# A change to a kernel

A Trainium2 kernel in raw Bass. Each change is traced through the code before it is run; then its result is given, and at the end why.

## The inputs

From the reference program:

~~~python
kernel_name = 'mk_seq_preln_d2_jaxref_r8_5db1d4'
~~~

The reference program's inputs, by name, type and shape:

~~~text
L0_attn_x: float32 [4, 512, 256]
L0_attn_Wq: float32 [256, 256]
L0_attn_bq: float32 [256]
L0_attn_Wkv: float32 [32, 256]
L0_attn_bkv: float32 [32]
L0_ffn_gate_w: float32 [2, 256]
L0_ffn_w_gate: float32 [2, 1024, 256]
L0_ffn_w_up: float32 [2, 1024, 256]
L0_ffn_w_down: float32 [2, 256, 1024]
L1_attn_W_xproj: float32 [48, 256]
L1_attn_W_dt: float32 [256, 32]
L1_attn_b_dt: float32 [256]
L1_attn_A_log: float32 [256, 8]
L1_attn_D_param: float32 [256]
L1_ffn_gate_w: float32 [64, 256]
L1_ffn_w_gate: float32 [64, 256, 176]
L1_ffn_w_up: float32 [64, 256, 176]
L1_ffn_w_down: float32 [64, 176, 256]
L1_ffn_sh_gate: float32 [352, 256]
L1_ffn_sh_up: float32 [352, 256]
L1_ffn_sh_down: float32 [256, 352]
~~~

## The kernel

This version passes the check below. Parts that the changes do not touch are left out, as marked.

~~~python
from contextlib import ExitStack
import concourse.bass as bass
from concourse import mybir
F32 = mybir.dt.float32
U32 = mybir.dt.uint32
I32 = mybir.dt.int32
ALU = mybir.AluOpType
ACT = mybir.ActivationFunctionType
AX = mybir.AxisListType.X
P = 128
B, L, D = 4, 512, 256
N = B * L
J = L // P
K = D // P
H, HD = 16, 16
QKV = D + 2 * HD
FF = 1024
HALF = FF // 512
S0 = J + 1
SLOTS = S0 * P
STEPS = S0 * HALF
NS = 8
R = D // 8
GROUP = 2
GROUPS = K * NS // GROUP
PER_CHUNK = GROUPS // K
# ... lines 27 to 45 left out
NEWTON = 3
LN = 3 * J + 3 + 3 * NEWTON
AT_DIFF, AT = 4, 9
RT_SEL, RT_DIFF, RT = J + 1, J + 2, J + 11
# ... lines 50 to 55 left out
ROUNDS = CAP // 8
RD = 2 * ROUNDS + 1
class Ring:
    def __init__(self, slots):
        self.slots, self.k, self.wide = slots, 0, False
    def next(self, uses=1):
        k = self.k
        self.free_at = k - (0 if self.wide else 1)
        self.wide = uses > 1
        self.k += uses
        return k % self.slots, k
    def so_far(self):
        return self.k
def wait_from_one(eng, sem, count):
    if not isinstance(count, int) or count > 0:
        eng.wait_ge(sem, count)
def wait_apart(eng, passed, *waits):
    for sem, value in waits:
        wait_from_one(eng, sem, value)
    if any(not isinstance(v, int) for _, v in waits):
        eng.sem_inc(passed, 1)
def build(nc, x, wq_t, bq, wkv_t, bkv, gate0, wg0_t, wu0_t, wd0_t, wx_t, wdt_t, b_dt, a_log, d_par,
          gate1_t, wgu1, wd1, shg_t, shu_t, shd_t, out):
    with ExitStack() as ctx:
        def sb(name, shape, dt=F32):
            return ctx.enter_context(nc.sbuf_tensor(name, shape, dt))
        def ps(name):
            return ctx.enter_context(nc.psum_tensor(name, [P, 512], F32))
        def sem(name):
            return ctx.enter_context(nc.semaphore(name))
        x_res = sb("x_res", [P, B * J, D])
        ident = sb("ident", [P, P])
        before_me = sb("before_me", [P, P])
        ones = sb("ones", [P, P])
        tok_local = sb("tok_local", [P, J])
        last_slot = sb("last_slot", [P, J])
        tok_value = sb("tok_value", [P, B * J])
        tile_thr = sb("tile_thr", [1, S0])
# ... lines 94 to 100 stand in the diff
        dn0 = big[:, 2 * K * 2 * FF:].rearrange("p (e c d) -> p e c d", e=2, c=8)
        front_sizes = dict(xn_f=J * D, front_t=K * S0 * P, xn_t=K * J * P, act_buf=4 * 512, mix=J * D, xs=S0 * D)
        front_area = sb("front_area", [P, sum(front_sizes.values())])
# ... lines 104 to 108 left out
        scan_sizes = dict(hs=HS_RING * GROUP * L, d_a=2 * GROUP * L, delta=K * L, sp_z=K * L, d_diag=K * P)
# ... lines 110 to 123 left out
        w_x = sb("w_x", [P, K, R + 2 * NS])
        w_dt = sb("w_dt", [R, D])
        bdt_col = sb("bdt_col", [P, K])
        a_col = sb("a_col", [P, K, NS])
# ... lines 128 to 140 left out
        xs_t = front_t.rearrange("p (k j t) -> p k j t", k=K, j=S0)
        act_buf = in_front["act_buf"]
        h0 = act_buf[:, 0:1024].rearrange("p (s f) -> p s f", s=2)
        h0_t = act_buf[:, 1024:2048].rearrange("p (s f) -> p s f", s=2)
# ... lines 145 to 154 stand in the diff
        qkv = xf[:, :, 0:QKV]
        back_t = sb("back_t", [P, K, J, P])
# ... lines 157 to 163 stand in the diff
        delta = in_scan["delta"].rearrange("p (c l) -> p c l", c=K)
        d_a = in_scan["d_a"].rearrange("p (i n l) -> p i n l", i=2, n=GROUP)
        hs = in_scan["hs"].rearrange("p (i n l) -> p i n l", i=HS_RING, n=GROUP)
# ... lines 167 to 176 left out
        work = sb("work", [CAP, CAP + L])
# ... lines 178 to 180 left out
        idx_get, idx_put = (att_s[:].rearrange("p r n -> p (r n)")[:, n:n + PAIRS].bitcast(U32)
# ... lines 182 to 200 left out
        turn_ps = [ps("turn_ps0"), ps("turn_ps1")]
        ssm_ps = ps("ssm_ps")
        misc_ps = ps("misc_ps")
# ... lines 204 to 210 stand in the diff
        part_rows = nc.dram_tensor("part_rows", (PART_ROWS, D), F32).ap()
        part_of = part_rows[0:PER_TOKEN * N, :].rearrange("(i p r) d -> i p (r d)", p=P, r=PER_TOKEN)[:, :, D:D + part_size]
        x_loaded = [sem(f"x_loaded{b}") for b in range(B)]
        w_attn_loaded = sem("w_attn_loaded")
        w_ffn_loaded = sem("w_ffn_loaded")
        w_ssm_loaded = sem("w_ssm_loaded")
        w_tail_loaded = sem("w_tail_loaded")
        pool_consts = sem("pool_consts")
# ... lines 219 to 224 stand in the diff
        misc_moved = sem("misc_moved")
        gap_ready = sem("gap_ready")
# ... lines 227 to 232 left out
        ln_steps = [sem(f"ln_steps{i}") for i in range(4)]
        attn_steps = sem("attn_steps")
        attn_exp = sem("attn_exp")
# ... lines 236 to 242 stand in the diff
        x_after_ffn = sem("x_after_ffn")
        bc_stored = sem("bc_stored")
# ... lines 245 to 262 left out
        table_stored = sem("table_stored")
# ... lines 264 to 279 left out
        part_loaded = [sem(f"part_loaded{i}") for i in range(TILES)]
        parts_summed = sem("parts_summed")
# ... lines 282 to 305 stand in the diff
        def in_stage(uses, name, s):
            if uses is MISCS and name == "ffn":
                return 1 if s >= 3 and s % HALF == 1 else 0
            return 0 if name == "ffn" and s == 0 else uses.get(name, 0)
# ... lines 310 to 328 stand in the diff
        block = ctx.enter_context(nc.Block())
        @block.sync
        def _(sp):
            _, misc, _, _ = rings()
            def row(v, n):
                return v.rearrange("(o n) -> o n", o=1).broadcast_to([P, n])
            xv = x.rearrange("(t p) d -> p t d", p=P)
# ... lines 336 to 343 stand in the diff
                for g, w in ((0, wg0_t), (1, wu0_t)):
                    sp.dma_start(gu0[:, e, :, g, :], w[e].rearrange("(k p) f -> p k f", p=P)
                                 ).then_inc(w_ffn_loaded, 16)
                sp.dma_start(dn0[:, e, :, :], wd0_t[e].rearrange("(c p) d -> p c d", p=P)).then_inc(w_ffn_loaded, 16)
            for b in range(1, B):
# ... lines 349 to 357 left out
            sp.dma_start(w_shd[:, 0:2, :], shd_t[0:256, :].rearrange("(c p) d -> p c d", p=P)).then_inc(w_tail_loaded, 16)
            sp.dma_start(w_shd[0:SH_ROWS[2], 2, :], shd_t[256:FSH, :]).then_inc(w_tail_loaded, 16)
# ... lines 360 to 366 stand in the diff
                sp.dma_start(ysorted_dram.rearrange("(s p) d -> p s d", p=P), xs).then_inc(ys_stored, 16)
            def ssm_proj(b, _):
                _, use = misc.next(1 + K)
                wait_apart(sp, passed["sp"], (misc_moved, use + 1))
                sp.dma_start(bc_dram, x_dbl[R:R + 2 * NS, :]).then_inc(bc_stored, 16)
                wait_apart(sp, passed["sp"], (bc_stored, (b + 1) * 16))
                wait_apart(sp, passed["sp"], (hc_ready, b * GROUPS))
                sp.dma_start(bc[:].rearrange("p n l -> p (n l)"),
                             bc_dram.rearrange("(o n) l -> o (n l)", o=1).broadcast_to([P, 2 * NS * L])
                             ).then_inc(bc_loaded, 16)
            def places(b, _):
                wait_apart(sp, passed["sp"], (scores_copied, b + 1))
                sp.dma_start(table[0:N, :].rearrange("(b j p) d -> p b j d", b=B, p=P)[:, b, :, :],
                             xf[:]).then_inc(table_stored, 16)
            def ssm_exp(b, _):
                for j in range(J):
                    sp.dma_start(part_of[b * J + j].rearrange("p (r d) -> p r d", r=TOPK),
                                 zeros[:, 0:D].unsqueeze(1).broadcast_to([P, TOPK, D])).then_inc(parts_clear, 16)
            def weights(p):
                if p < AHEAD_IN_BIG:
                    sp.wait_ge(y_copied, B * S0)
                elif p < AHEAD_EARLY:
                    sp.wait_ge(x_after_ffn, B * J)
                elif p < RING - 1:
                    sp.wait_ge(group_summed, B * GROUPS)
                elif p < RING:
                    sp.wait_ge(hc_ready, B * GROUPS)
# ... lines 394 to 397 left out
            def weights_ahead(b, _):
                for p in range(AHEAD_EARLY):
                    weights(p)
            def weights_more(b, _):
# ... lines 402 to 404 left out
            run(sp, dict(ffn_load=ffn_load, ffn_out=ffn_out, ssm_proj=ssm_proj, ssm_exp=ssm_exp, places=places,
                         weights_ahead=weights_ahead, weights_more=weights_more),
                [(misc, MISCS, ("ssm_proj",))])
# ... lines 408 to 415 left out
        def _(pool):
            nc.gpsimd.memset(zeros[:], 0.0).then_inc(pool_consts, 1)
            nc.gpsimd.memset(ones[:], 1.0).then_inc(pool_consts, 1)
# ... lines 419 to 422 left out
            nc.gpsimd.affine_select(out=before_me[:], in_=ones[:], compare_op=ALU.is_gt, fill=0.0, base=0,
                                    pattern=[[1, P]], channel_multiplier=-1).then_inc(pool_consts, 1)
            for dst, pattern, base, mult in ((tok_local[:], [[P, J]], 0, 1),
                                             (last_slot[:], [[-P, J]], SLOTS - 1, -1),
                                             (tok_value[:], [[-PER_TOKEN * L, B], [TOPK - PER_TOKEN * P, J]],
                                              PER_TOKEN * N, -PER_TOKEN),
                                             (tile_thr[:], [[-P, S0]], L, 0),
# ... lines 430 to 452 stand in the diff
            def fetch(p):
                pool.indirect_dma_start(xg[p % ROW_RING], None, table,
                                        bass.IndirectOffsetOnAxis(idx_get[:, p:p + 1], 0)
# ... lines 456 to 461 stand in the diff
                    fetch(p)
            run(pool, dict(route_slots=route_slots, ffn_out=ffn_out, gates=gates, tables=tables))
            for p in range(PAIRS):
                pool.wait_ge(yo_halves, 2 * (p + 1))
                pool.indirect_dma_start(part_rows, bass.IndirectOffsetOnAxis(idx_put[:, p:p + 1], 0),
# ... lines 467 to 470 left out
        def _(pe):
            turn, misc, gu, _ = rings()
            expert_of, gu_use, h_use = {}, {}, {}
            def transposes(blocks, *ready):
                slot, use = turn.next()
                wait_apart(pe, passed["pe"], (turn_moved, use - 1), *ready)
# ... lines 477 to 484 left out
            def attn_turn(b, _):
                if b == 0:
                    pe.wait_ge(pool_consts, 10)
                    pe.wait_ge(w_attn_loaded, 16 * 5)
                pe.wait_ge(ln_steps[0], (b + 1) * LN)
                turn_tiles(xn_f, J)
            def attn_qkv(b, j):
                _, use = misc.next()
# ... lines 493 to 499 stand in the diff
                _, use = misc.next()
                wait_from_one(pe, misc_moved, use)
                pe.matmul(misc_ps[:, 0:J], before_me[:], rt[:, 6, 0:J], start=True, stop=True)
                pe.matmul(misc_ps[:, J:2 * J], ones[:], rt[:, 6, 0:J], start=True, stop=True).then_inc(misc_filled, 1)
            def ffn_in(b, _):
                if b == 0:
# ... lines 506 to 512 stand in the diff
                j, half = s // HALF, s % HALF
                slot, use = gu.next()
                gu_use[s] = use
                wait_from_one(pe, gu_used, gu.free_at)
                for g, bank in ((0, gate_ps[slot]), (1, up_ps[slot])):
                    for k in range(K):
                        mm = pe.matmul(bank[:], xs_t[:, k, j, :],
                                       gu0[:, expert_of[j], k, g, half * 512:(half + 1) * 512],
# ... lines 521 to 526 left out
            def down(b, j):
                _, use = misc.next()
                pe.wait_ge(turn_moved, h_use[j * HALF + HALF - 1] + 1)
                wait_apart(pe, passed["pe"], (misc_moved, use))
                for half in range(HALF):
                    for c in range(4):
                        mm = pe.matmul(misc_ps[:, 0:D], h0_t[:, half, c * P:(c + 1) * P],
                                       dn0[:, expert_of[j], half * 4 + c, :],
                                       start=(half == 0 and c == 0), stop=(half == HALF - 1 and c == 3))
                mm.then_inc(misc_filled, 1)
            def ffn(b, s):
# ... lines 538 to 542 left out
            def ffn_tail(b, _):
                turn_h(b, STEPS - 1)
                down(b, S0 - 1)
            def ssm_in(b, _):
                pe.wait_ge(w_ssm_loaded, 16 * 5)
                pe.wait_ge(ln_steps[2], (b + 1) * LN)
                turn_tiles(xn_s, J)
            def ssm_proj(b, _):
                _, use = misc.next()
                pe.wait_ge(misc_moved, use)
                for k in range(K):
                    mm = pe.matmul(misc_ps[0:R + 2 * NS, :], w_x[:, k, :], y_fm[:, k, :],
                                   start=(k == 0), stop=(k == K - 1))
                mm.then_inc(misc_filled, 1)
                for c in range(K):
                    _, use = misc.next()
                    pe.wait_ge(misc_moved, use)
                    pe.matmul(misc_ps[:], w_dt[:, c * P:(c + 1) * P], x_dbl[0:R, :], start=True, stop=True
                              ).then_inc(misc_filled, 1)
            def sum_states(b, g):
                c = g // PER_CHUNK
                if b == 0 and g == 0:
                    pe.wait_ge(diag_ready, K)
                if g % PER_CHUNK == 0:
                    wait_from_one(pe, y_moved, b * K + c)
                    pe.matmul(ssm_ps[:], d_diag[:, c, :], y_fm[:, c, :], start=True, stop=False)
                pe.wait_ge(hc_ready, b * GROUPS + g + 1)
                for n in range(GROUP):
                    mm = pe.matmul(ssm_ps[:], ident[:], hs[:, g % HS_RING, n, :], start=False,
# ... lines 572 to 580 stand in the diff
                for j0 in range(0, J, 2):
                    transposes([((jj * K + c) * P, P, P, y_fm[:, c, (j0 + jj) * P:(j0 + jj + 1) * P])
                                for jj in range(2) for c in range(K)])
            def gates_in(b, _):
                pe.wait_ge(w_tail_loaded, 16 * 5)
                pe.wait_ge(ln_steps[3], (b + 1) * LN)
                turn_tiles(xf, J)
            def gates(b, _):
                _, use = misc.next()
                pe.wait_ge(misc_moved, use)
                for j in range(J):
                    for k in range(K):
                        mm = pe.matmul(misc_ps[:, j * E:(j + 1) * E], gate_t[:, k, j, :], w_g1[:, k, :],
                                       start=(k == 0), stop=(k == K - 1))
                mm.then_inc(misc_filled, 1)
            def places(b, _):
                transposes([(j * P, P, E, marked[:, j, 0:E]) for j in range(J)], (top_steps, (b + 1) * TOP))
            def shared_mm(b, m):
                rows = SH_ROWS[m]
                slot, use = gu.next(2 if m == 2 else 1)
# ... lines 601 to 610 left out
            def shared_out(b, h):
                pe.wait_ge(gu_used, shared_used[b])
                _, use = misc.next()
                pe.wait_ge(misc_moved, use)
# ... lines 615 to 620 left out
            def tables(b, _):
# ... lines 622 to 624 left out
            run(pe, dict(attn_turn=attn_turn, attn_qkv=attn_qkv, route_slots=route_slots, ffn_in=ffn_in, ffn=ffn,
                         ffn_tail=ffn_tail, ssm_in=ssm_in, ssm_proj=ssm_proj, ssm=ssm, ssm_skip=ssm_skip,
                         ssm_out=ssm_out, gates_in=gates_in, gates=gates, places=places, shared_mm=shared_mm, shared_out=shared_out, tables=tables))
# ... lines 628 to 680 left out
        def _(act):
            act.preload_act_table_set("exp_and_others")
            turn, misc, gu, _ = rings()
            def move_turned(out_ap, of_bank):
                slot, use = turn.next()
                act.wait_ge(turn_filled, use + 1)
                nc.scalar.copy(out_ap, of_bank(turn_ps[slot])).then_inc(turn_moved, 1)
# ... lines 688 to 692 left out
            def attn_turn(b, _):
                move_tiles(xn_attn_t, J)
            def attn_qkv(b, j):
# ... lines 696 to 702 stand in the diff
                    act.sem_inc(qkv_copied, 1)
            def attn_score(b, _):
                act.wait_ge(attn_steps, b * AT + AT_DIFF)
                nc.scalar.activation(att_s[:, 3, :], att_s[:, 2, :], ACT.Exp, scale=HD ** -0.5).then_inc(attn_exp, 1)
            def route_gate(b, _):
                act.wait_ge(route_steps, b * RT + RT_DIFF)
                nc.scalar.activation(rt[:, 3, 0:J], rt[:, 2, 0:J], ACT.Exp).then_inc(route_exp, 1)
            def ffn_in(b, _):
                move_tiles(xs_t, S0)
            def half_tanh(rows, uses):
                slot, use = gu.next(uses)
                act.wait_ge(gu_filled, use + uses)
# ... lines 715 to 719 left out
            def move_y(b, j):
                _, use = misc.next()
                act.wait_ge(misc_filled, use + 1)
                nc.scalar.copy(xs[:, j, :], misc_ps[:, 0:D]).then_inc(misc_moved, 1)
                act.wait_ge(misc_moved, use + 1)
                act.sem_inc(y_copied, 1)
            def ffn(b, s):
# ... lines 727 to 731 left out
            def ffn_tail(b, _):
                move_h(STEPS - 1)
                move_y(b, S0 - 1)
            def ssm_in(b, _):
# ... lines 736 to 738 left out
                move_tiles(back_t, J)
            def ssm_proj(b, _):
# ... lines 741 to 747 stand in the diff
                    act.wait_ge(misc_filled, use + 1)
                    nc.scalar.activation(sp_z[:, c, :], misc_ps[:], ACT.Identity, bias=bdt_col[:, c:c + 1]
                                         ).then_inc(misc_moved, 1)
                act.wait_ge(misc_moved, use + 1)
                act.sem_inc(z_copied, 1)
            def ssm_exp(b, _):
# ... lines 754 to 761 left out
            def ssm_delta(b, _):
# ... lines 763 to 767 left out
            def ssm(b, g):
                c, n0 = g // (NS // GROUP), g % (NS // GROUP) * GROUP
                if g == 0:
# ... lines 771 to 777 stand in the diff
                    nc.scalar.activation(d_a[:, g % 2, n, 1:L], delta[:, c, 1:L], ACT.Exp,
                                         scale=a_col[:, c, n0 + n:n0 + n + 1]).then_inc(da_ready, 1)
            def move_sum(b, c):
                act.wait_ge(group_summed, b * GROUPS + (c + 1) * PER_CHUNK)
                nc.scalar.copy(y_fm[:, c, :], ssm_ps[:]).then_inc(y_moved, 1)
            def ssm_skip(b, _):
                move_sum(b, K - 1)
            def gates_in(b, _):
                move_tiles(gate_t, J)
            def gates(b, _):
                _, use = misc.next()
                act.wait_ge(misc_moved, use + 1)
                nc.scalar.activation(sc[:], sc[:], ACT.Exp).then_inc(gate_exp, 1)
            def places(b, _):
                wait_from_one(act, round_steps, b * RD)
                act.wait_ge(dve_consts, 4)
                move_turned(work[:, CAP:CAP + L], lambda bank: bank[0:E, :])
            def shared_mm(b, m):
                half_tanh(SH_ROWS[m], 2 if m == 2 else 1)
            def tables(b, _):
                move_turned(ids_t, lambda bank: bank[:, 0:E])
            run(act, dict(attn_turn=attn_turn, attn_qkv=attn_qkv, attn_score=attn_score, route_gate=route_gate, ffn_in=ffn_in, ffn=ffn,
                          ffn_tail=ffn_tail, ssm_in=ssm_in, ssm_proj=ssm_proj, ssm_exp=ssm_exp, ssm_delta=ssm_delta, ssm=ssm,
                          ssm_skip=ssm_skip, gates_in=gates_in, gates=gates, places=places, shared_mm=shared_mm,
                          tables=tables),
                [(misc, MISCS, ("attn_qkv", "ssm_proj", "gates", "ffn", "ffn_tail")), (turn, TURNS, ("attn_turn", "ffn_in", "ffn", "ffn_tail", "ssm_in", "gates_in", "places", "tables"))])
            def move_rows(p):
                act.wait_ge(xg_turned, p + 1)
                nc.scalar.copy(xg_t[:, p % 2, :, :], turn_ps[0][:, 0:K * P].rearrange("p (k t) -> p k t", k=K)
# ... lines 807 to 827 left out
        def _(dve):
            turn, misc, gu, silu_ring = rings()
            tt, ts, stt = nc.vector.tensor_tensor, nc.vector.tensor_scalar, nc.vector.scalar_tensor_tensor
            reduce, recip = nc.vector.tensor_reduce, nc.vector.reciprocal
            def wide(ap, n):
                return ap.unsqueeze(2).broadcast_to([P, ap.shape[1], n])
            def norm(n, b, dst):
# ... lines 835 to 837 left out
                wait_apart(dve, passed["dve"], (s, b * LN + J))
                for j in range(J):
                    nc.vector.bn_aggr(mv[:, j, :], ln_st[n][:, j, :]).then_inc(s, 1)
                dve.wait_ge(s, b * LN + 2 * J)
                ts(w[:, 0, :], mv[:, :, 1], EPS, None, ALU.add).then_inc(s, 1)
                dve.wait_ge(s, b * LN + 2 * J + 1)
                v, t, r = (w[:, row, :] for row in range(3))
                ts(t.bitcast(I32), v.bitcast(I32), 1, None, ALU.logical_shift_right).then_inc(s, 1)
                dve.wait_ge(s, b * LN + 2 * J + 2)
                ts(r.bitcast(I32), t.bitcast(I32), -1.0, float(HALF_EXPONENT), ALU.mult, ALU.add).then_inc(s, 1)
                for step in range(NEWTON):
                    dve.wait_ge(s, b * LN + 2 * J + 3 + 3 * step)
                    tt(t, r, r, ALU.mult).then_inc(s, 1)
                    dve.wait_ge(s, b * LN + 2 * J + 4 + 3 * step)
                    stt(out=t, in0=t, scalar=-0.5, in1=v, op0=ALU.mult, op1=ALU.mult).then_inc(s, 1)
                    dve.wait_ge(s, b * LN + 2 * J + 5 + 3 * step)
                    stt(out=r, in0=t, scalar=1.5, in1=r, op0=ALU.add, op1=ALU.mult).then_inc(s, 1)
                dve.wait_ge(s, b * LN + 2 * J + 3 + 3 * NEWTON)
# ... lines 856 to 858 left out
            def attn_in(b, _):
# ... lines 860 to 869 left out
            def attn_score(b, _):
# ... lines 871 to 873 left out
                tt(w4, q4, k4, ALU.mult).then_inc(attn_steps, 1)
                dve.wait_ge(attn_steps, b * AT + 1)
                reduce(score, mix.rearrange("p j (h d) -> p (j h) d", h=H), AX, ALU.add).then_inc(attn_steps, 1)
                dve.wait_ge(attn_steps, b * AT + 2)
                reduce(best, score.unsqueeze(2), AX, ALU.max).then_inc(attn_steps, 1)
                dve.wait_ge(attn_steps, b * AT + 3)
                tt(diff, score, best, ALU.subtract).then_inc(attn_steps, 1)
            def attn_add(b, _):
                v4 = qkv[:, :, D + HD:QKV].unsqueeze(2).broadcast_to([P, J, H, HD])
                dve.wait_ge(attn_exp, b + 1)
                reduce(den, ex.unsqueeze(2), AX, ALU.add).then_inc(attn_steps, 1)
                dve.wait_ge(attn_steps, b * AT + 5)
                recip(rec, den).then_inc(attn_steps, 1)
                dve.wait_ge(attn_steps, b * AT + 6)
                tt(prob, ex, rec, ALU.mult).then_inc(attn_steps, 1)
                dve.wait_ge(attn_steps, b * AT + 7)
                tt(w4, v4, prob.rearrange("p (j h) -> p j h", j=J).unsqueeze(3).broadcast_to([P, J, H, HD]),
                   ALU.mult).then_inc(attn_steps, 1)
                dve.wait_ge(attn_steps, b * AT + 8)
                xb = x_res[:, bass.ds(b * J, J), :]
                tt(xb, xb, mix, ALU.add).then_inc(attn_steps, 1)
                wait_apart(dve, passed["dve"], (attn_steps, (b + 1) * AT))
            def route_gate(b, _):
                norm(1, b, xn_f)
                dve.wait_ge(ln_steps[1], (b + 1) * LN)
                s = route_steps
                if b == 0:
                    dve.wait_ge(w_attn_loaded, 16 * 5)
                    tt(g0_row[:, 1, :], g0_row[:, 1, :], g0_row[:, 0, :], ALU.subtract).then_inc(gap_ready, 1)
                    dve.wait_ge(gap_ready, 1)
                gap = rt[:, 0, 0:J]
                for j in range(J):
                    nc.vector.tensor_tensor_reduce(out=mix[:, j, :], in0=xn_f[:, j, :], in1=g0_row[:, 1, :],
                                                   scale=1.0, scalar=0.0, op0=ALU.mult, op1=ALU.add,
                                                   accum_out=rt[:, 0, j:j + 1]).then_inc(s, 1)
                dve.wait_ge(s, b * RT + J)
                ts(rt[:, 6, 0:J], gap, 0.0, None, ALU.is_gt).then_inc(s, 1)
                stt(out=rt[:, 2, 0:J], in0=gap, scalar=-1.0, in1=gap, op0=ALU.mult, op1=ALU.min).then_inc(s, 1)
            def route_slots(b, _):
                s = route_steps
# ... lines 914 to 920 stand in the diff
                dve.wait_ge(misc_moved, use + 1)
                nc.vector.tensor_tensor_scan(rt[:, 8, 0:J], ones[:, 0:J], rt[:, 7, J:2 * J], 0.0,
                                             ALU.mult, ALU.add).then_inc(s, 1)
                tt(rt[:, 9, 0:J], rt[:, 7, 0:J], rt[:, 7, J:2 * J], ALU.subtract).then_inc(s, 1)
                tt(rt[:, 10, 0:J], rt[:, 6, 0:J], last_slot[:], ALU.mult).then_inc(s, 1)
                dve.wait_ge(s, b * RT + J + 7)
                tt(rt[:, 11, 0:J], rt[:, 9, 0:J], rt[:, 8, 0:J], ALU.add).then_inc(s, 1)
# ... lines 928 to 935 stand in the diff
                dve.wait_ge(tanh_ready, n + 1)
                s = sig[0:rows, slot, :]
                stt(out=s, in0=s, scalar=1.0, in1=gate_ps[slot][0:rows, :], op0=ALU.add, op1=ALU.mult
                    ).then_inc(silu_steps, 1)
                dve.wait_ge(silu_steps, n + 1)
                w = 512 // uses
# ... lines 942 to 960 stand in the diff
                wait_from_one(dve, group_summed, b * GROUPS)
                norm(2, b, xn_s)
            def ssm_proj(b, _):
                if b == 0:
                    dve.wait_ge(a_ready, 1)
                    for c in range(K):
                        ts(d_diag[:, c, :], ident[:], d_col[:, c:c + 1], None, ALU.mult).then_inc(diag_ready, 1)
                    ts(a_col[:], a_col[:], -1.0, None, ALU.mult).then_inc(a_ready, 1)
            def ssm_delta(b, _):
                s, done = z_steps, b * ZS
                dve.wait_ge(sp_funcs, b * SF + 3)
                stt(out=delta, in0=soft_t, scalar=1.0, in1=delta, op0=ALU.add, op1=ALU.mult).then_inc(s, 1)
                dve.wait_ge(sp_funcs, b * SF + 4)
                stt(out=soft_t, in0=soft_t, scalar=3.0, in1=sp_e, op0=ALU.add, op1=ALU.mult).then_inc(s, 1)
                for i, square in enumerate((soft_s0, soft_s1)):
                    dve.wait_ge(sp_funcs, b * SF + 5 + i)
                    dve.wait_ge(s, done + 2 + i)
                    stt(out=soft_t, in0=square, scalar=SOFT_ADD[i], in1=soft_t, op0=ALU.add, op1=ALU.mult
                        ).then_inc(s, 1)
                dve.wait_ge(s, done + 4)
                stt(out=delta, in0=sp_z, scalar=0.0, in1=soft_t, op0=ALU.max, op1=ALU.add).then_inc(s, 1)
            def ssm(b, g):
                c, n0 = g // PER_CHUNK, g % PER_CHUNK * GROUP
                flat = "p n l -> p (n l)"
                buf, at = hs[:, g % HS_RING, :, :], b * GROUPS + g
                if g == 0:
                    dve.wait_ge(bc_loaded, (b + 1) * 16)
                if n0 == 0:
                    dve.wait_ge(z_steps, (b + 1) * ZS)
                    tt(sp_z[:, c, :], delta[:, c, :], y_fm[:, c, :], ALU.mult).then_inc(du_ready, 1)
# ... lines 991 to 996 left out
                nc.vector.tensor_tensor_scan(buf.rearrange(flat), d_a[:, g % 2, :, :].rearrange(flat),
                                             buf.rearrange(flat), 0.0, ALU.mult, ALU.add).then_inc(scanned, 1)
                dve.wait_ge(scanned, at + 1)
                tt(buf, buf, bc[:, NS + n0:NS + n0 + GROUP, :], ALU.mult).then_inc(hc_ready, 1)
            def ssm_out(b, _):
                for j0 in range(0, J, 2):
# ... lines 1003 to 1005 left out
                    tt(xb, xb, turn_ps[slot][:].rearrange("p (j d) -> p j d", j=2), ALU.add).then_inc(x_after_ssm, 1)
                wait_apart(dve, passed["dve"], (x_after_ssm, (b + 1) * (J // 2)))
                dve.sem_inc(turn_moved, J // 2)
            def gates_in(b, _):
                wait_apart(dve, passed["dve"], (table_stored, b * 16))
                norm(3, b, xf)
            def gates(b, _):
# ... lines 1013 to 1018 left out
                tt(sc[:], lg, wide(sc_s[:, 0, :], E), ALU.subtract).then_inc(misc_moved, 1)
                dve.wait_ge(gate_exp, b + 1)
                reduce(sc_s[:, 1, :], sc[:], AX, ALU.add).then_inc(s, 1)
                dve.wait_ge(s, b * GT + 2)
                recip(sc_s[:, 2, :], sc_s[:, 1, :]).then_inc(s, 1)
                dve.wait_ge(s, b * GT + 3)
                wait_from_one(dve, scores_copied, b)
                tt(sc66[:, :, 0:E], sc[:], wide(sc_s[:, 2, :], E), ALU.mult).then_inc(s, 1)
                wait_apart(dve, passed["dve"], (s, (b + 1) * GT))
            def places(b, _):
# ... lines 1029 to 1036 left out
                wait_apart(dve, passed["dve"], (s, b * TOP + J + 2))
# ... lines 1038 to 1041 left out
                ts(chosen[:], marked[:, :, 0:E], -3.0, None, ALU.is_equal).then_inc(s, 1)
# ... lines 1043 to 1047 left out
                stt(out=nth[:], in0=nth[:], scalar=-1.0, in1=wide(tok_value[:, bass.ds(b * J, J)], E),
                    op0=ALU.mult, op1=ALU.add).then_inc(s, 1)
                dve.wait_ge(s, b * TOP + 2 * J + 5)
                tt(marked[:, :, 0:E], nth[:], chosen[:], ALU.mult).then_inc(s, 1)
            values_turned = {}
            def rounds(b, m):
# ... lines 1054 to 1056 left out
                first, last = m * ROUNDS // 3, (m + 1) * ROUNDS // 3
# ... lines 1058 to 1066 left out
            def shared(b, m):
                silu(SH_ROWS[m], hsh_t[0:SH_ROWS[m], m, :], 2 if m == 2 else 1)
            def shared_out(b, h):
                _, use = misc.next()
                dve.wait_ge(misc_filled, use + 1)
                xb = x_res[:, bass.ds(b * J + 2 * h, 2), :]
                tt(xb, xb, misc_ps[:].rearrange("p (j d) -> p j d", j=2), ALU.add).then_inc(misc_moved, 1)
# ... lines 1074 to 1079 left out
            def tables(b, _):
                stt(out=ids_z, in0=keep[:], scalar=0.0, in1=slot_no[:], op0=ALU.is_equal, op1=ALU.mult
                    ).then_inc(ids_steps, 1)
                dve.wait_ge(ids_steps, 1)
                for half in range(2):
                    stt(out=ids[:, half, :], in0=ids_z, scalar=float(PER_TOKEN * N), in1=keep[:], op0=ALU.add, op1=ALU.subtract
                        ).then_inc(ids_steps, 1)
                turn.next()
                dve.wait_ge(turn_moved, turn.so_far())
                by_pair = ids_t.rearrange("p (n e) -> p n e", e=2)
                for e in range(2):
                    rows = slice(e * CAP, (e + 1) * CAP)
                    nc.vector.tensor_copy(idx_put[rows, :], by_pair[rows, :, e]).then_inc(ids_steps, 1)
# ... lines 1093 to 1099 stand in the diff
                [(turn, TURNS, ("ssm_out", "tables")),
                 (misc, MISCS, ("route_slots", "gates", "shared_out"))])
            def weigh(p):
# ... lines 1103 to 1105 left out
                for e in range(2):
                    rows = slice(e * CAP, (e + 1) * CAP)
                    col = D + e + 2 * p
                    ts(yo[rows, at_yo, :], y_ps[par][rows, 0:D], xg[slot][rows, col:col + 1], None,
                       ALU.mult).then_inc(yo_halves, 1)
            def pair(p):
# ... lines 1112 to 1114 left out
                stt(out=s, in0=s, scalar=1.0, in1=gate_ps[par][:, 0:F1], op0=ALU.add, op1=ALU.mult
                    ).then_inc(silu1_steps, 1)
                dve.wait_ge(silu1_steps, p + 1)
                stt(out=h1[:, par, :], in0=s, scalar=0.5, in1=gate_ps[par][:, F1:FSH], op0=ALU.mult, op1=ALU.mult
# ... lines 1119 to 1125 left out
            for i in range(0, TILES, 2):
                part, xt = parts[i + 1], x_res[:, i + 1, :]
                dve.wait_ge(part_loaded[i + 1], 16)
                tt(part[:, 0:half], part[:, 0:half], part[:, half:2 * half], ALU.add).then_inc(part_steps, 1)
                dve.wait_ge(part_steps, 3 * (i // 2) + 1)
                tt(part[:, 0:D], part[:, 0:D], part[:, D:2 * D], ALU.add).then_inc(part_steps, 1)
                tt(xt, xt, part[:, 2 * D:3 * D], ALU.add).then_inc(part_steps, 1)
                dve.wait_ge(part_steps, 3 * (i // 2) + 3)
                tt(xt, xt, part[:, 0:D], ALU.add).then_inc(out_ready, 1)
                dve.wait_ge(parts_summed, i // 2 + 1)
                tt(x_res[:, i, :], x_res[:, i, :], sum_ps[i], ALU.add).then_inc(out_ready, 1)
# ... lines 1137 to 1167 left out
~~~

## The check

Each version is built for the chip and then run in the instruction-level simulator with its race detector on. The run must end, and the outputs must be finite and agree with the reference within bounds. A version can fail by a data race, a semaphore race, a deadlock, NaN or inf, wrong values, a read of memory that it has not written, or a refusal by the build. The simulator fills memory that was never written with NaN and refuses most reads of bytes that still belong to an earlier tile. The race detector takes semaphore waits and drains, with what follows from them, as order. Queue order serves between TensorE's matmuls and transposes, except in the row-tile case below; on another engine it does not order a compute instruction's write after an earlier compute instruction's read, whatever the distance. It also counts as data races, when nothing orders them, two engines on one PSUM bank and 32-partition quadrant, reads included; two matmuls from different row tiles of one tiling mode into one bank and quadrant; and two Pool instructions in which different Q7 cores both read or both write the same 16 partitions, the cores being counted from each operand's start partition. A wait on an engine's compute instruction covers its earlier compute instructions. Most reads of SBUF or PSUM bytes last written under another tensor's name are refused, padding included.

## Change 1, to the kernel above

~~~diff
--- before.py
+++ after.py
@@ -94,7 +94,6 @@
         slot_no = sb("slot_no", [E, CAP])
         zeros = sb("zeros", [P, XW])
         w_qkv = sb("w_qkv", [P, K, QKV])
-        b_qkv = sb("b_qkv", [P, QKV])
         g0_row = sb("g0_row", [P, 2, D])
         big = sb("big", [P, 2 * K * 2 * FF + 2 * 8 * D])
         gu0 = big[:, 0:2 * K * 2 * FF].rearrange("p (e k g f) -> p e k g f", e=2, k=K, g=2)
@@ -145,10 +144,9 @@
         att_s = sb("att_s", [P, 7, J * H])
         mix = in_front["mix"].rearrange("p (j d) -> p j d", j=J)
         rt = sb("rt", [P, 13, 2 * J])
-        rt_ex = sb("rt_ex", [1, S0], I32)
-        slot_new = sb("slot_new", [P, J], U32)
-        slot_idx = sb("slot_idx", [P, J], U32)
-        slot_w = sb("slot_w", [P, J])
+        rt_ex = sb("rt_ex", [1, B, S0], I32)
+        slot_idx = sb("slot_idx", [P, B, J], U32)
+        slot_w = sb("slot_w", [P, B, J])
         xs = in_front["xs"].rearrange("p (s d) -> p s d", s=S0)
         sig = sb("sig", [P, 2, 512])
         xf = sb("xf", [P, J, XW])
@@ -157,7 +155,9 @@
         y_fm = back_t[:].rearrange("p k j t -> p k (j t)")
         gate_t = sb("gate_t", [P, K, J, P])
         gate_fm = gate_t[:].rearrange("p k j t -> p k (j t)")
-        x_dbl = sb("x_dbl", [R + 2 * NS, L])
+        x_dbl_area = sb("x_dbl", [P, L])
+        x_dbl = x_dbl_area[0:R + 2 * NS, :]
+        b_qkv = x_dbl_area[64:65, 0:QKV]
         bc = sb("bc", [P, 2 * NS, L])
         sp_z = in_scan["sp_z"].rearrange("p (c l) -> p c l", c=K)
         hsh_t = sb("hsh_t", [P, 3, L])
@@ -204,7 +204,7 @@
         y_ps = [ssm_ps, misc_ps]
         banks = (*gate_ps, *up_ps, *turn_ps, ssm_ps, misc_ps)
         sum_ps = {i: banks[i // 2][:, 0:D] for i in range(0, TILES, 2)}
-        sorted_dram = nc.dram_tensor("sorted_dram", (SLOTS, D), F32).ap()
+        sorted_dram = [nc.dram_tensor(f"sorted_dram{b}", (SLOTS, D), F32).ap() for b in range(B)]
         ysorted_dram = nc.dram_tensor("ysorted_dram", (SLOTS, D), F32).ap()
         bc_dram = nc.dram_tensor("bc_dram", (2 * NS, L), F32).ap()
         table = nc.dram_tensor("table", (TABLE_ROWS, XW), F32).ap()
@@ -219,6 +219,7 @@
         dve_consts = sem("dve_consts")
         a_ready = sem("a_ready")
         scratch_clear = sem("scratch_clear")
+        sorted_clear = [sem(f"sorted_clear{b}") for b in range(B)]
         turn_filled = sem("turn_filled")
         turn_moved = sem("turn_moved")
         misc_filled = sem("misc_filled")
@@ -236,7 +237,6 @@
         route_steps = sem("route_steps")
         route_exp = sem("route_exp")
         rows_sorted = sem("rows_sorted")
-        slot_kept = sem("slot_kept")
         sorted_loaded = sem("sorted_loaded")
         ys_stored = sem("ys_stored")
         yt_loaded = sem("yt_loaded")
@@ -282,24 +282,35 @@
         part_steps = sem("part_steps")
         out_ready = sem("out_ready")
         passed = {e: sem(f"passed_{e}") for e in ("sp", "pool", "pe", "dve")}
-        order = [("F", "ffn_in"), ("B", "ssm_in"), ("B", "ssm_proj"), ("G", "gates_in"), ("B", "ssm_exp"),
-                 ("F", "ffn", 0), ("A", "attn_in"), ("G", "gates"), ("B", "ssm_delta"), ("F", "ffn", 1),
-                 ("A", "attn_turn"), ("G", "places"), ("B", "ssm", 0), ("A", "attn_qkv", 0), ("F", "ffn", 2),
-                 ("A", "attn_qkv", 1), ("G", "rounds", 0), ("B", "ssm", 1), ("F", "ffn", 3),
-                 ("A", "attn_qkv", 2), ("G", "rounds", 1), ("F", "ffn", 4), ("A", "attn_qkv", 3), ("B", "ssm", 2),
-                 ("F", "ffn", 5), ("A", "attn_score"), ("G", "rounds", 2), ("F", "ffn", 6), ("B", "ssm", 3),
-                 ("A", "attn_add"), ("F", "ffn", 7), ("A", "route_gate"), ("F", "ffn", 8), ("B", "ssm", 4),
-                 ("F", "ffn", 9), ("A", "route_slots"), ("G", "shared_mm", 0), ("F", "ffn_tail"),
-                 ("G", "shared", 0), ("B", "ssm", 5), ("G", "shared_mm", 1), ("G", "shared", 1), ("B", "ssm", 6),
-                 ("G", "shared_mm", 2), ("G", "shared", 2), ("W", "weights_ahead"), ("B", "ssm", 7),
-                 ("F", "ffn_out"), ("A", "ffn_load"), ("G", "shared_out", 0), ("B", "ssm_skip"), ("W", "weights_more"), ("B", "ssm_out"),
-                 ("N", "ssm_norm"), ("G", "shared_out", 1),
-                 ("L", "gates_in"), ("L", "gates"), ("L", "places"), ("L", "rounds", 0), ("L", "rounds", 1),
-                 ("L", "rounds", 2), ("L", "shared_mm", 0), ("L", "shared_mm", 1), ("L", "tables"),
-                 ("L", "shared", 0), ("L", "shared", 1), ("L", "shared_mm", 2), ("L", "shared", 2),
-                 ("L", "shared_out", 0), ("L", "shared_out", 1)]
+        def attention(b):
+            return [("attn_in", b), ("attn_turn", b), ("attn_qkv", b, 0), ("attn_qkv", b, 1), ("attn_qkv", b, 2),
+                    ("attn_qkv", b, 3), ("attn_score", b), ("attn_add", b), ("route_gate", b), ("route_slots", b)]
+        first = [*attention(0), ("ffn_load", 0), ("ffn_in", 0)]
+        others = [*attention(1), *attention(2), *attention(3)]
+        for i in range(STEPS):
+            first += [("ffn", 0, i), *others[3 * i:3 * i + 3]]
+        first += [("ffn_tail", 0), ("ffn_out", 0), ("ffn_load", 1), ("ssm_norm", 0)]
+        streams = [("F", "ffn_in"), ("F", "ffn", 0), ("B", "ssm_in"), ("B", "ssm_proj"), ("G", "gates_in"),
+                   ("B", "ssm_exp"), ("F", "ffn", 1), ("G", "gates"), ("B", "ssm_delta"), ("F", "ffn", 2),
+                   ("G", "places"), ("B", "ssm", 0), ("F", "ffn", 3), ("B", "ssm", 1), ("F", "ffn", 4),
+                   ("G", "rounds", 0), ("B", "ssm", 2), ("F", "ffn", 5), ("B", "ssm", 3), ("F", "ffn", 6),
+                   ("G", "rounds", 1), ("B", "ssm", 4), ("F", "ffn", 7), ("F", "ffn", 8), ("B", "ssm", 5),
+                   ("F", "ffn", 9), ("G", "rounds", 2), ("F", "ffn_tail"), ("B", "ssm", 6), ("W", "weights_ahead"),
+                   ("G", "shared_mm", 0), ("G", "shared", 0), ("B", "ssm", 7), ("G", "shared_mm", 1),
+                   ("G", "shared", 1), ("F", "ffn_out"), ("G", "shared_mm", 2), ("F", "ffn_load"), ("F", "ssm_norm"),
+                   ("G", "shared", 2), ("B", "ssm_skip"), ("W", "weights_more"), ("B", "ssm_out"),
+                   ("G", "shared_out", 0), ("G", "shared_out", 1)]
+        last = [("gates_in",), ("gates",), ("places",), ("rounds", 0), ("rounds", 1), ("rounds", 2), ("shared_mm", 0),
+                ("shared_mm", 1), ("tables",), ("shared", 0), ("shared", 1), ("shared_mm", 2), ("shared", 2),
+                ("shared_out", 0), ("shared_out", 1)]
+        def turn_of(b):
+            batch = {"F": b + 1, "B": b, "G": b - 1, "W": b}
+            there = {"F": b + 1 < B, "B": True, "G": b > 0, "W": b == B - 1}
+            return [(name, batch[side] + (name == "ffn_load"), *part) for side, name, *part in streams
+                    if there[side] and not (name == "ffn_load" and b + 2 == B)]
+        order = [*first, *(stage for b in range(B) for stage in turn_of(b)),
+                 *((name, B - 1, *part) for name, *part in last)]
         order = [(*stage, 0)[0:3] for stage in order]
-        AHEAD = {"A": 2, "F": 1, "B": 0, "W": 0, "G": -1, "L": -1, "N": 1}
         TURNS = dict(attn_turn=2, ffn_in=3, ffn=1, ffn_tail=1, ssm_in=2, ssm_out=2, gates_in=2, places=1,
                      tables=1)
         MISCS = dict(attn_qkv=1, route_slots=1, ssm_proj=1 + K, gates=1, shared_out=1, ffn=1, ffn_tail=1)
@@ -310,19 +321,12 @@
         def rings():
             return Ring(2), Ring(1), Ring(2), Ring(1)
         def run(eng, stages, skips=()):
-            def turn_of(batch, sides):
-                for side, name, s in order:
-                    if side not in sides:
-                        continue
-                    for ring, uses, mine in skips:
-                        if name not in mine and in_stage(uses, name, s):
-                            ring.next(uses[name])
-                    if name in stages:
-                        stages[name](batch + AHEAD[side], s)
-            batches = {"A": range(B), "F": range(B), "B": range(B), "W": [B - 1], "G": range(B - 1), "L": [B - 1],
-                       "N": range(B)}
-            for turn_no in range(-2, B + 1):
-                turn_of(turn_no, [side for side in AHEAD if turn_no + AHEAD[side] in batches[side]])
+            for name, batch, s in order:
+                for ring, uses, mine in skips:
+                    if name not in mine and in_stage(uses, name, s):
+                        ring.next(uses[name])
+                if name in stages:
+                    stages[name](batch, s)
         def run_pairs(part):
             for p in range(PAIRS):
                 part(p)
@@ -336,8 +340,8 @@
             sp.dma_start(x_res[:, 0:J, :], xv[:, 0:J, :]).then_inc(x_loaded[0], 16)
             sp.dma_start(w_qkv[:, :, 0:D], wq_t.rearrange("(k p) n -> p k n", p=P)).then_inc(w_attn_loaded, 16)
             sp.dma_start(w_qkv[:, :, D:QKV], wkv_t.rearrange("(k p) n -> p k n", p=P)).then_inc(w_attn_loaded, 16)
-            sp.dma_start(b_qkv[:, 0:D], row(bq, D)).then_inc(w_attn_loaded, 16)
-            sp.dma_start(b_qkv[:, D:QKV], row(bkv, 2 * HD)).then_inc(w_attn_loaded, 16)
+            sp.dma_start(b_qkv[:, 0:D], bq.rearrange("(o n) -> o n", o=1)).then_inc(w_attn_loaded, 16)
+            sp.dma_start(b_qkv[:, D:QKV], bkv.rearrange("(o n) -> o n", o=1)).then_inc(w_attn_loaded, 16)
             sp.dma_start(g0_row[:].rearrange("p e d -> p (e d)"),
                          row(gate0.rearrange("e d -> (e d)"), 2 * D)).then_inc(w_attn_loaded, 16)
             for e in range(2):
@@ -360,7 +364,7 @@
             def ffn_load(b, _):
                 wait_apart(sp, passed["sp"], (rows_sorted, (b + 1) * 16 * J))
                 wait_apart(sp, passed["sp"], (x_after_ffn, b * J))
-                sp.dma_start(xs, sorted_dram.rearrange("(s p) d -> p s d", p=P)).then_inc(sorted_loaded, 16)
+                sp.dma_start(xs, sorted_dram[b].rearrange("(s p) d -> p s d", p=P)).then_inc(sorted_loaded, 16)
             def ffn_out(b, _):
                 wait_apart(sp, passed["sp"], (y_copied, (b + 1) * S0))
                 wait_apart(sp, passed["sp"], (yt_loaded, b * 16 * J))
@@ -430,23 +434,23 @@
                                              (slot_no[:], [[1, CAP]], 0, CAP)):
                 nc.gpsimd.iota(dst, pattern, base=base, channel_multiplier=mult,
                                allow_small_or_imprecise_dtypes=True).then_inc(pool_consts, 1)
-            pool.dma_start(sorted_dram.rearrange("(s p) d -> p s d", p=P),
-                           zeros[:, 0:D].unsqueeze(1).broadcast_to([P, S0, D])).then_inc(scratch_clear, 16)
+            for b in range(B):
+                pool.dma_start(sorted_dram[b].rearrange("(s p) d -> p s d", p=P),
+                               zeros[:, 0:D].unsqueeze(1).broadcast_to([P, S0, D])).then_inc(sorted_clear[b], 16)
             empty_rows = table[N:TABLE_ROWS, :].rearrange("(a p) d -> p a d", p=P)
             pool.dma_start(empty_rows, zeros[:].unsqueeze(1).broadcast_to(empty_rows.shape)
                            ).then_inc(scratch_clear, 16)
-            pool.wait_ge(scratch_clear, 32)
             def route_slots(b, _):
-                wait_apart(pool, passed["pool"], (ln_steps[1], (b + 1) * LN), (route_steps, (b + 1) * RT),
-                           (sorted_loaded, b * 16))
+                wait_apart(pool, passed["pool"], (ln_steps[1], (b + 1) * LN), (route_steps, (b + 1) * RT))
+                pool.wait_ge(sorted_clear[b], 16)
                 for j in range(J):
-                    pool.indirect_dma_start(sorted_dram, bass.IndirectOffsetOnAxis(slot_new[:, j:j + 1], 0),
+                    pool.indirect_dma_start(sorted_dram[b], bass.IndirectOffsetOnAxis(slot_idx[:, b, j:j + 1], 0),
                                             xn_f[:, j, :], None).then_inc(rows_sorted, 16)
             def ffn_out(b, _):
-                wait_apart(pool, passed["pool"], (slot_kept, (b + 1) * 2), (ys_stored, (b + 1) * 16))
+                wait_apart(pool, passed["pool"], (ys_stored, (b + 1) * 16))
                 for j in range(J):
                     pool.indirect_dma_start(xs[:, j, :], None, ysorted_dram,
-                                            bass.IndirectOffsetOnAxis(slot_idx[:, j:j + 1], 0)).then_inc(yt_loaded, 16)
+                                            bass.IndirectOffsetOnAxis(slot_idx[:, b, j:j + 1], 0)).then_inc(yt_loaded, 16)
             def gates(b, _):
                 wait_apart(pool, passed["pool"], (gate_steps, (b + 1) * GT))
                 nc.gpsimd.tensor_copy(xf[:, :, D:XW], sc66[:, :, 0:E]).then_inc(scores_copied, 1)
@@ -456,6 +460,7 @@
                                         ).then_inc(xg_loaded[p % ROW_RING], 16)
             def tables(b, _):
                 pool.wait_ge(ids_steps, 6)
+                pool.wait_ge(scratch_clear, 16)
                 pool.wait_ge(table_stored, 16 * B)
                 pool.wait_ge(parts_clear, 16 * TILES)
                 for p in range(ROW_RING):
@@ -493,7 +498,7 @@
                 wait_from_one(pe, misc_moved, use)
                 for k in range(K):
                     pe.matmul(misc_ps[:, 0:QKV], xn_attn_t[:, k, j, :], w_qkv[:, k, :], start=(k == 0), stop=False)
-                pe.matmul(misc_ps[:, 0:QKV], ones[0:1, :], b_qkv[0:1, :], start=False, stop=True
+                pe.matmul(misc_ps[:, 0:QKV], ones[64:65, :], b_qkv, start=False, stop=True
                           ).then_inc(misc_filled, 1)
             def route_slots(b, _):
                 pe.wait_ge(route_steps, b * RT + RT_SEL)
@@ -506,7 +511,7 @@
                     pe.wait_ge(w_ffn_loaded, 16 * 6)
                 wait_apart(pe, passed["pe"], (route_steps, (b + 1) * RT))
                 for j in range(S0):
-                    expert_of[j] = pe.value_load(rt_ex[0:1, j:j + 1], min_val=0, max_val=1)
+                    expert_of[j] = pe.value_load(rt_ex[0:1, b, j:j + 1], min_val=0, max_val=1)
                 pe.wait_ge(sorted_loaded, (b + 1) * 16)
                 turn_tiles(xs, S0)
             def gate_up(b, s):
@@ -572,9 +577,10 @@
                                    stop=(g % PER_CHUNK == PER_CHUNK - 1 and n == GROUP - 1))
                 mm.then_inc(group_summed, 1)
             def ssm(b, g):
-                if g >= 1:
-                    sum_states(b, g - 1)
+                if g >= 2:
+                    sum_states(b, g - 2)
             def ssm_skip(b, _):
+                sum_states(b, GROUPS - 2)
                 sum_states(b, GROUPS - 1)
             def ssm_out(b, _):
                 pe.wait_ge(y_moved, (b + 1) * K)
@@ -696,7 +702,6 @@
                 _, use = misc.next()
                 act.wait_ge(misc_filled, use + 1)
                 wait_from_one(act, attn_steps, b * AT)
-                wait_from_one(act, table_stored, 16 * (b - 2))
                 nc.scalar.copy(qkv[:, j, :], misc_ps[:, 0:QKV]).then_inc(misc_moved, 1)
                 if j == J - 1:
                     act.wait_ge(misc_moved, use + 1)
@@ -741,7 +746,7 @@
                 _, use = misc.next()
                 act.wait_ge(misc_filled, use + 1)
                 wait_from_one(act, bc_stored, b * 16)
-                nc.scalar.copy(x_dbl[:], misc_ps[0:R + 2 * NS, :]).then_inc(misc_moved, 1)
+                nc.scalar.copy(x_dbl, misc_ps[0:R + 2 * NS, :]).then_inc(misc_moved, 1)
                 wait_from_one(act, dbu_ready, b * GROUPS)
                 for c in range(K):
                     _, use = misc.next()
@@ -771,7 +776,7 @@
                     act.wait_ge(z_steps, (b + 1) * ZS)
                     act.wait_ge(a_ready, 2)
                     act.wait_ge(dve_consts, 1)
-                if g == PER_CHUNK + 1:
+                if g == PER_CHUNK + 2:
                     move_sum(b, 0)
                 wait_from_one(act, scanned, b * GROUPS + max(g - 1, 0))
                 for n in range(GROUP):
@@ -914,7 +919,7 @@
                 dve.wait_ge(route_exp, b + 1)
                 ts(rt[:, 4, 0:J], rt[:, 3, 0:J], 1.0, None, ALU.add).then_inc(s, 1)
                 dve.wait_ge(s, b * RT + J + 3)
-                recip(rt[:, 5, J:2 * J], rt[:, 4, 0:J]).then_inc(s, 1)
+                recip(slot_w[:, b, :], rt[:, 4, 0:J]).then_inc(s, 1)
                 _, use = misc.next()
                 dve.wait_ge(misc_filled, use + 1)
                 nc.vector.tensor_copy(rt[:, 7, :], misc_ps[:, 0:2 * J]).then_inc(misc_moved, 1)
@@ -928,8 +933,8 @@
                 dve.wait_ge(s, b * RT + J + 8)
                 tt(rt[:, 12, 0:J], tok_local[:], rt[:, 11, 0:J], ALU.subtract).then_inc(s, 1)
                 dve.wait_ge(s, b * RT + J + 9)
-                tt(slot_new[:], rt[:, 12, 0:J], rt[:, 10, 0:J], ALU.add).then_inc(s, 1)
-                ts(rt_ex[:], tile_thr[:], rt[0:1, 8, J - 1:J], None, ALU.is_le).then_inc(s, 1)
+                tt(slot_idx[:, b, :], rt[:, 12, 0:J], rt[:, 10, 0:J], ALU.add).then_inc(s, 1)
+                ts(rt_ex[:, b, :], tile_thr[:], rt[0:1, 8, J - 1:J], None, ALU.is_le).then_inc(s, 1)
             def silu(rows, dst, uses):
                 slot, use = gu.next(uses)
                 _, n = silu_ring.next()
@@ -942,19 +947,13 @@
                 for u in range(0, 512, w):
                     stt(out=dst[:, u:u + w], in0=s[:, u:u + w], scalar=0.5, in1=up_ps[slot][0:rows, u:u + w],
                         op0=ALU.mult, op1=ALU.mult).then_inc(gu_used, 1)
-            def ffn_in(b, _):
-                wait_from_one(dve, yt_loaded, b * 16 * J)
-                dve.wait_ge(route_steps, (b + 1) * RT)
-                nc.vector.tensor_copy(slot_idx[:], slot_new[:]).then_inc(slot_kept, 1)
-                nc.vector.tensor_copy(slot_w[:], rt[:, 5, J:2 * J]).then_inc(slot_kept, 1)
             def ffn(b, s):
                 silu(P, h0[:, s % 2, :], 1)
             def ffn_out(b, _):
                 dve.wait_ge(yt_loaded, (b + 1) * 16 * J)
-                dve.wait_ge(slot_kept, (b + 1) * 2)
                 for j in range(J):
                     xt = x_res[:, b * J + j, :]
-                    stt(out=xt, in0=xs[:, j, :], scalar=slot_w[:, j:j + 1], in1=xt,
+                    stt(out=xt, in0=xs[:, j, :], scalar=slot_w[:, b, j:j + 1], in1=xt,
                         op0=ALU.mult, op1=ALU.add).then_inc(x_after_ffn, 1)
                 wait_apart(dve, passed["dve"], (x_after_ffn, (b + 1) * J))
             def ssm_norm(b, _):
@@ -1093,7 +1092,7 @@
                 dve.wait_ge(ids_steps, 5)
                 ts(idx_get, idx_put, 3, None, ALU.logical_shift_right).then_inc(ids_steps, 1)
             run(dve, dict(attn_in=attn_in, attn_score=attn_score, attn_add=attn_add,
-                          route_gate=route_gate, route_slots=route_slots, ffn_in=ffn_in, ffn=ffn, ffn_out=ffn_out,
+                          route_gate=route_gate, route_slots=route_slots, ffn=ffn, ffn_out=ffn_out,
                           ssm_norm=ssm_norm, ssm_proj=ssm_proj, ssm_delta=ssm_delta, ssm=ssm,
                           ssm_out=ssm_out, gates_in=gates_in, gates=gates, places=places, shared=shared,
                           shared_out=shared_out, rounds=rounds, tables=tables),
~~~

### Trace

1. Inventory, in diff order.
- `b_qkv` loses its own tensor. `rt_ex`, `slot_idx` and `slot_w` gain a batch axis, and `slot_new` goes.
- `x_dbl` becomes rows 0:48 of a `[P, L]` area, and `b_qkv` becomes row 64 of it.
- `sorted_dram` becomes four DRAM tensors with four `sorted_clear` semaphores. `slot_kept` goes.
- `order` is rebuilt with absolute batches, and `run` walks it once.
- SP: the two bias loads take one row; `ffn_load` reads `sorted_dram[b]`.
- Pool: per-batch clears; the `sorted_loaded` wait goes; `scratch_clear` is awaited in `tables`.
- PE: the bias matmul reads partition 64, `value_load` is indexed by batch, and `sum_states` lags by two.
- ACT: the `table_stored` wait goes, `x_dbl` is an AP, and `move_sum` moves to `PER_CHUNK + 2`.
- DVE: `recip` writes `slot_w[:, b, :]`, the slot writes go to batch slices, and `ffn_in` is gone.

2. Shapes and space. R = 32 and NS = 8, so `x_dbl` is rows 0:48 and row 64 is disjoint from it. Per partition, removing `b_qkv` frees 288*4 = 1152 bytes. The batch axes add well under 200 bytes, so the total shrinks.

3. Is the bias row written before it is read? The loads before `pe.wait_ge(w_attn_loaded, 16 * 5)` are still five: two weights, two biases and `g0_row`, which makes 80. Both halves, 0:256 and 256:288, land under the tensor named "x_dbl", the one that is read. Later writes by `nc.scalar.copy(x_dbl, ...)` stop at partition 47.

4. Is the bias matmul legal? `ones[64:65, :]` and `b_qkv` both start at partition 64, one of the allowed starts 0/32/64/96. It accumulates after two 128-row matmuls in the same PSUM bank. The Trainium skill's PSUM page reports a collision between different row tiles of one tiling mode, and the full-array matmuls are in another mode. The next user of `misc_ps` waits for `misc_moved`, so no other small row tile is in flight there. The operands are legal; the ordering between the full tile and tile 64 is the one point with some doubt left.

5. Order by hand. STEPS = 10 and `others` holds 30 stages, three per ffn step, so none is dropped. `first` ends with `ffn_out` 0, `ffn_load` 1, `ssm_norm` 0. Turn 0 has F = 1 and B = 0, with `ffn_load` 2. Turn 1 has F = 2, B = 1, G = 0, with `ffn_load` 3. Turn 2 has F = 3, and `b + 2 == B` drops the load. Turn 3 has B = 3, G = 2 and W, and then `last` runs batch 3. Each batch gets each stage once, except `weights_ahead`, `weights_more` and `tables`, which run only with batch 3.

6. Do the rings agree? PE, ACT and DVE advance `turn` and `misc` along this same list. For `gu`, the shared stages all follow `ffn` 9 as mm0, sh0, mm1, sh1, mm2, sh2 with no ffn between, so DVE and PE count alike. After `ssm_out`, DVE adds 2 to `turn_moved`. PE's next use U+2 needs U+1, which cannot be met without that increment, so ACT's next move comes after it.

7. Attention of batches 1 to 3 during ffn of batch 0. Can `qkv` in `xf` meet the gates data? The first `gates_in` is in turn 1, after all DVE attention, and DVE has read each `qkv` by then. The removed `table_stored` wait guarded only the old overlap. `rt` rows are reused across batches: DVE's `dve.wait_ge(s, b * RT + J)` requires all increments of earlier batches, and PE's read of `rt[:, 6]` ended before `misc_filled` was passed. `mix` is covered by the same waits.

8. Route counts. J+2 increments come in the gate stage. Then one each for add and `recip`, three to J+7, then J+8, J+9 and two more make J+11 = RT. `slot_w` is complete at the J+7 wait, long before `ffn_out` reads it, so the removed `slot_kept` waits leave no gap. Pool waited for `(b + 1) * RT` in `route_slots` before it uses `slot_idx[:, b, ...]` in `ffn_out`. PE waits for the same count before `value_load`.

9. Can `xn_f` be rewritten while scatters still read it? For batch 1, `attn_in` follows DVE `ffn(0, 0)`, whose data came through `sorted_loaded` and so `rows_sorted` 64. For batch 2 the scatters of batch 1 need `rows_sorted` 128, and nothing in ffn of batch 0 gives it. The same ordering decides whether a later scatter's increments could help meet `ffn_load`'s wait. The body of DVE `attn_in` is left out. No printed removal touches a `rows_sorted` wait, so no fault can be shown from the printed lines.

10. Clears. The `sorted_dram[b]` clear ends at 16 before its scatters, by `pool.wait_ge(sorted_clear[b], 16)`. SP's load follows `rows_sorted` and so follows the clear too. With one buffer per batch, the removed `sorted_loaded` wait has no DRAM hazard left. `scratch_clear` now has one DMA, and `tables` waits for 16 before it fetches the empty rows.

11. `xs` reuse. `ffn_load(1)` waits for `x_after_ffn` 4, after DVE has read the gathered rows. `ffn_load(2)` waits for 8 and stands after `ffn_out(1)`. Both can be met.

12. SSM lag. PE `ssm(2)` sums group 0, `ssm(5)` sums group 3, `ssm(6)` sums group 4, and the skip sums 6 and 7. ACT at g = 6 waits for `group_summed` 4, given in PE `ssm(5)`. PE's group 4 then waits for `y_moved`, given by ACT at g = 6, so there is no cycle. A two-slot `hs` ring would need group g-2 summed for DVE `ssm(g)`, and PE does that in its own `ssm(g)` without needing DVE's. HS_RING and that wait are left out.

13. `ssm_norm(1)` now stands before `ssm_skip(0)` and waits for `group_summed` 8. PE reaches the skip after `shared_mm` 2, which needs only `shared` 0, already issued by DVE. PE's groups 6 and 7 need `hc_ready` 8, given by DVE `ssm` 7. There is no deadlock. The wait also orders the `xn_s` write after all `hs` reads.

14. Tail weights. SP `weights_ahead` in turn 3 waits for `y_copied` 20 and `x_after_ffn` 16, both reached in turn 2. `weights_more` may wait for `group_summed` 32, given at the skip before it.

15. Weighing. No certain fault appears. The riskiest access is the early rewrite of `xn_f` against the pending scatters, whose guard is not printed; a race there is the main alternative, with the row-64 matmul behind it. The riskiest new access with a printed guard is the scatter into `sorted_dram[b]`, closed by `pool.wait_ge(sorted_clear[b], 16)`. The forecast is a pass.

Verdict before the run: it passes the check (chance of passing: 76 in 100).

### Result

The version passed the check.

## Why change 1 passed

A near version deadlocked:

~~~text
DeadlockException: Deadlock detected!
simulate(): machine quiescent with 30 timeline(s) still parked — deadlock:
  core 0 I-1256: parked on SemWait { wait: SyncWait { sync_type: semaphore, id: 119, ant_name: Some("misc_moved"), wait_mode: sem_ge_imm, wait_value: Some(19), wait_reg: None }, receive_overhead_ns: 29 }
  core 0 I-327: parked on SemWait { wait: SyncWait { sync_type: semaphore, id: 128, ant_name: Some("ln_steps1"), wait_mode: sem_ge_imm, wait_value: Some(96), wait_reg: None }, receive_overhead_ns: 8 }
[cut]
~~~

From that version to this one:

~~~diff
--- before.py
+++ after.py
@@ -703,5 +703,4 @@
                 act.wait_ge(misc_filled, use + 1)
                 wait_from_one(act, attn_steps, b * AT)
-                wait_from_one(act, table_stored, 16 * (b - 2))
                 nc.scalar.copy(qkv[:, j, :], misc_ps[:, 0:QKV]).then_inc(misc_moved, 1)
                 if j == J - 1:
~~~

The case is decided by a rule of the code: an engine walks the single `order` list, so a wait must be met by a stage that can run without that engine passing it. `first` places all of `attention(3)` inside the ffn steps of batch 0. The first `table_stored` increment comes from SP `places` of batch 0, which `turn_of(1)` emits.

The near version kept `wait_from_one(act, table_stored, 16 * (b - 2))`. For b = 1 and 2 the value is not positive and is skipped. For b = 3 it is 16, and ACT parks.

The message fits. Before `("attn_qkv", 3, 0)` the misc ring has 15 uses from three attentions and 3 from ffn steps 3, 5 and 7, so that use is 18. ACT never moves it, and PE's next use, 19, waits for `misc_moved` 19. `ln_steps1` at 96 is Pool's `(b + 1) * LN` with b = 3 and LN = 24. The ACT line itself is not in the cut message; the one-line diff pins it.

The old order used the wait to keep `qkv`, which lies in `xf`, off rows still being stored. Now the first `norm(3, b, xf)` comes after all attention, and `wait_apart(dve, passed["dve"], (attn_steps, (b + 1) * AT))` ends each batch's `qkv` reads.

The trace in hindsight. The forecast was right. Step 7 decided it: the removed wait "guarded only the old overlap", and the first `gates_in` is in turn 1. It did not add that keeping the wait would park ACT at batch 3.

No conclusion of a step is false, but some details are. Step 13 names `ssm_norm(1)` and `ssm_skip(0)`, which stand in turn 0, where `turn_of` emits no "G" stage, so PE meets no `shared_mm` 2 before that skip; the argument applies from turn 1 on. Step 6 says the shared stages all run as mm0, sh0, mm1, sh1, mm2, sh2, but `last` has mm0, mm1, `tables`, sh0, sh1, mm2, sh2; the counts still agree, since no ffn stands between them. Step 9 rests on the left-out body of `attn_in`, step 12 on HS_RING and a left-out wait, and step 13 on the left-out body of `shared_mm`. In step 4 the claim that the full-array matmuls "are in another mode" is a guess. The pass settles these doubts for the checker, including the `xn_f` race named as the main alternative, which this version does not show. The chip was not run.

To carry over. When stages are moved to run earlier in a shared issue order, evaluate each remaining wait for every batch, and check that its producer's stage can still be reached without the waiting engine; a wait inherited from the old overlap can become a cycle.
